# A change to a kernel

A Trainium2 kernel in Tile for eight cores. Each change is traced through the code before it is run; then its result is given, and at the end why.

## The inputs

From the reference program:

~~~python
kernel_name = 'mk_audio_tower_d1_tok_audfeat512_r4_466a31'
~~~

The reference program's inputs, by name, type and shape, before any split over the cores:

~~~text
x: bfloat16 [8, 750, 128]
L0_tok_W1: bfloat16 [128, 512]
L0_tok_b1: bfloat16 [512]
L0_tok_W2: bfloat16 [512, 512]
L0_tok_b2: bfloat16 [512]
L0_tok_W3: bfloat16 [512, 1]
L0_tok_b3: bfloat16 [1]
L0_attn_norm_w: bfloat16 [1, 1, 128]
L0_attn_w_qkv: bfloat16 [128, 1536]
L0_attn_mem_kv: bfloat16 [2, 8, 64, 8]
L0_attn_w_out: bfloat16 [512, 128]
L0_attn_b_out: bfloat16 [128]
L0_attn_out_norm_w: bfloat16 [1, 1, 128]
L0_ffn_switch_w: bfloat16 [16, 128]
L0_ffn_switch_b: bfloat16 [16]
L0_ffn_expert_w: bfloat16 [16, 128, 128]
L0_ffn_expert_b: bfloat16 [16, 128]
~~~

## The kernel

This version passes the check below.

~~~python
import numpy as np
import ml_dtypes
import concourse.bass as bass
import concourse.tile as tile
from concourse import mybir
from concourse.libnrt import PhysicalAddress, get_dma_mask_from_physical, logical_to_physical_core_id
F32 = mybir.dt.float32
BF16 = mybir.dt.bfloat16
AF = mybir.ActivationFunctionType
OP = mybir.AluOpType
AX = mybir.AxisListType
T, C, H, G, E = 750, 128, 512, 375, 16
NJ, NI, P = 6, 3, 125
CAP = 225.0
LN2 = float(np.log(2.0))
ALL = ("core_a", "core_b", "hbm")
ENG = 8
FOLD = 5
def _to_rank0(arm):
    dst = logical_to_physical_core_id(arm.logical - arm.logical % 8, arm.node_id_4, trn_type="TRN2")
    free = get_dma_mask_from_physical(arm.pa.phys, dst)
    engines = [e for e in range(16) if free >> e & 1][-ENG:]
    assert len(engines) == ENG and dst // 8 == arm.pa.phys // 8
    return PhysicalAddress.from_phys(dst), sum(1 << e for e in engines)
def input_shard_spec():
    return {"x": (ALL, None, None)}
def _consts():
    bf = ml_dtypes.bfloat16
    k = np.arange(128)
    ident = np.eye(128)
    tstrict = (k[:, None] < k[None, :]).astype(np.float64)
    tincl = (k[:, None] <= k[None, :]).astype(np.float64)
    e8t = np.stack([(2 * m + k[:, None] // 64 == np.arange(8)[None, :]) for m in range(4)], axis=1).reshape(128, 32)
    e8 = np.zeros((128, 512))
    e8[0:8] = np.arange(512)[None, :] // 64 == np.arange(8)[:, None]
    ones = np.ones((128, 128))
    rev = np.broadcast_to(np.concatenate([15.0 - np.arange(E), 3.0 - np.arange(E) // 4]), (128, 2 * E))
    tok = FOLD * (k % (P // FOLD)) + k // (P // FOLD)
    tperm = (tok[:, None] < tok[None, :]).astype(np.float64)
    cb = np.concatenate([tstrict, tincl, ones, ones / 128.0, 8.0 * e8t, e8, rev, -ident, tperm], axis=1).astype(bf)
    r = np.arange(8)
    before = (r[None, :, None] < r[:, None, None]) * np.ones((1, 1, 128))
    return cb, before.astype(np.float32).reshape(64, 128)
def kernel(tc, ins, outs):
    nc = tc.nc
    x = ins["x"]
    out = outs[0]
    cbn, befn = _consts()
    cb_d = nc.inline_tensor(cbn, name="cbf")
    bef_d = nc.inline_tensor(befn, name="cbef")
    ET = mybir.EngineType
    order = {ET.PE, ET.Activation, ET.DVE, ET.SP, ET.Pool}
    with tc.sbuf_pool(name="const", bufs=1) as cp, tc.sbuf_pool(name="work", bufs=1) as wp, tc.manual_schedule(engines=order):
        def sb(shape, dt, name):
            return wp.tile(shape, dt, name=name)
        nc.scalar.preload_act_table_set("gelu_and_others")
        xs = cp.tile([P, NJ, C], BF16, name="xs")
        xv = x[0].rearrange("(p j) c -> p j c", j=NJ)
        nc.sync.dma_start(out=xs[:, 0:3], in_=xv[:, 0:3])
        diag = sb([128, 128], F32, "diag")
        nc.gpsimd.iota(diag[:], pattern=[[-1, 128]], base=0, channel_multiplier=1, allow_small_or_imprecise_dtypes=True)
        b1r = cp.tile([4, 128], BF16, name="b1r")
        nc.gpsimd.dma_start(out=b1r[:], in_=ins["L0_tok_b1"].rearrange("(a b) -> a b", a=4))
        w1 = cp.tile([C, H], BF16, name="w1")
        nc.scalar.dma_start(out=w1[:], in_=ins["L0_tok_W1"][:])
        nc.sync.dma_start(out=xs[:, 3:6], in_=xv[:, 3:6])
        w2 = cp.tile([128, 4, H], BF16, name="w2")
        w2v = ins["L0_tok_W2"].rearrange("(k p) n -> p k n", p=128)
        nc.sync.dma_start(out=w2[:, 0:2], in_=w2v[:, 0:2])
        nc.sync.dma_start(out=w2[:, 2:4], in_=w2v[:, 2:4])
        smA = cp.tile([8, 128], BF16, name="smA")
        nc.scalar.dma_start(out=smA[0:4], in_=ins["L0_tok_b2"].rearrange("(a b) -> a b", a=4))
        nc.sync.dma_start(out=smA[4:8], in_=ins["L0_tok_W3"].rearrange("(a b) o -> a (b o)", a=4))
        warm = sb([128, 512], BF16, "warm")
        nc.vector.memset(warm[:], 0.0)
        identt = cp.tile([128, 128], BF16, name="identt")
        nc.vector.tensor_scalar(out=identt[:], in0=diag[:], scalar1=0.0, scalar2=None, op0=OP.is_equal)
        ident = identt[:]
        xsh = cp.tile([P, 1, C], BF16, name="xsh")
        nc.vector.memset(xsh[:], 0.0)
        nc.gpsimd.dma_start(out=xsh[0:P - 1], in_=x[0, NJ:].rearrange("(p j) c -> p j c", j=NJ)[:, 0:1])
        cb = cp.tile([128, cbn.shape[1]], BF16, name="cb")
        nc.sync.dma_start(out=cb[:], in_=cb_d[:])
        smB = cp.tile([17, 128], BF16, name="smB")
        nc.gpsimd.dma_start(out=smB[0:1], in_=ins["L0_attn_norm_w"][0])
        nc.gpsimd.dma_start(out=smB[1:17], in_=ins["L0_ffn_switch_w"][:])
        b3 = cp.tile([P, 1], BF16, name="b3")
        nc.gpsimd.dma_start(out=b3[:], in_=ins["L0_tok_b3"].rearrange("(a o) -> a o", a=1).broadcast_to([P, 1]))
        wqkv = cp.tile([C, 1536], BF16, name="wqkv")
        nc.sync.dma_start(out=wqkv[:], in_=ins["L0_attn_w_qkv"][:])
        mem = cp.tile([128, 2, 4, 8], BF16, name="mem")
        nc.gpsimd.dma_start(out=mem[:], in_=ins["L0_attn_mem_kv"].rearrange("t (m h) c n -> (h c) t m n", h=2))
        wout = cp.tile([128, 4, C], BF16, name="wout")
        nc.sync.dma_start(out=wout[:], in_=ins["L0_attn_w_out"].rearrange("(m p) o -> p m o", p=128))
        wob = cp.tile([128, C], BF16, name="wob")
        nc.gpsimd.dma_start(out=wob[:], in_=ins["L0_attn_out_norm_w"][0].broadcast_to([128, C]))
        bout = cp.tile([128, C], BF16, name="bout")
        sbias = cp.tile([128, E], BF16, name="sbias")
        eb = cp.tile([128, C], BF16, name="eb")
        for t in (bout, sbias, eb):
            nc.vector.memset(t[:], 0.0)
        nc.gpsimd.dma_start(out=bout[0:1], in_=ins["L0_attn_b_out"].rearrange("(a o) -> a o", a=1))
        nc.gpsimd.dma_start(out=sbias[0:1], in_=ins["L0_ffn_switch_b"].rearrange("(a o) -> a o", a=1))
        nc.gpsimd.dma_start(out=eb[0:E], in_=ins["L0_ffn_expert_b"][:])
        ew = cp.tile([128, E, C], BF16, name="ew")
        nc.sync.dma_start(out=ew[:], in_=ins["L0_ffn_expert_w"].rearrange("e f d -> f e d"))
        pid = nc.sync.partition_id()
        bef = cp.tile([128, 128], F32, name="bef")
        nc.vector.memset(bef[:], 0.0)
        nc.sync.dma_start(out=bef[0:8], in_=bef_d[bass.ds(pid * 8, 8), :])
        tstr = cb[:, 0:128]
        tinc = cb[:, 128:256]
        ones = cb[:, 256:384]
        ones128 = cb[:, 384:512]
        e8t = cb[:, 512:544].rearrange("p (m h) -> p m h", m=4)
        e8 = cb[:, 544:1056]
        rev2 = cb[0:P, 1056:1088].rearrange("p (a e) -> p a e", a=2)
        rev = cb[0:P, 1056:1072]
        nident = cb[:, 1088:1216]
        tperm = cb[:, 1216:1344]
        ngv = sb([P, G], F32, "ngv")
        nc.gpsimd.iota(ngv[:], pattern=[[-P, NI], [-1, FOLD], [-FOLD, P // FOLD]], base=0, channel_multiplier=0, allow_small_or_imprecise_dtypes=True)
        tstr_f = sb([P, P], F32, "tstr_f")
        ones375_f = sb([P, P], F32, "ones375_f")
        nc.gpsimd.memset(ones375_f[:], 1.0 / 375.0)
        nc.gpsimd.tensor_copy(out=tstr_f[:], in_=tstr[0:P, 0:P])
        hb3 = sb([P, 1], F32, "hb3")
        nc.gpsimd.tensor_scalar(out=hb3[:], in0=b3[:], scalar1=0.5, scalar2=None, op0=OP.mult)
        eps5 = sb([P, 1], F32, "eps5")
        nc.gpsimd.memset(eps5[:], 1e-5)
        two = sb([128, 1], BF16, "two")
        nc.gpsimd.memset(two[:], float(NJ * P) / G)
        six = sb([P, 1], F32, "six")
        nc.gpsimd.iota(six[:], pattern=[[0, 1]], base=0, channel_multiplier=NJ, allow_small_or_imprecise_dtypes=True)
        onej = sb([P, NJ], F32, "onej")
        nc.gpsimd.memset(onej[:], 1.0)
        xn = sb([128, 384], BF16, "xn")
        nc.gpsimd.memset(xn[:], 0.0)
        mvp = sb([128, 4, 128], BF16, "mvp")
        nc.gpsimd.memset(mvp[:], 0.0)
        nc.gpsimd.tensor_copy(out=mvp[:, :, 119:127], in_=mem[:, 1])
        bd = sb([128, 4, 128], BF16, "bd")
        nc.gpsimd.memset(bd[:], 0.0)
        nqT = sb([128, G], BF16, "nqT")
        nc.gpsimd.memset(nqT[:], 0.0)
        rqA = sb([128, G], BF16, "rqA")
        nc.gpsimd.memset(rqA[:], 0.0)
        rqB = sb([128, G], BF16, "rqB")
        nc.gpsimd.memset(rqB[:], 0.0)
        every = [sb([P // FOLD, 8, FOLD, C], BF16, "every%d" % i) for i in range(NI)]
        ekT = sb([128, 4, 384], BF16, "ekT")
        nc.gpsimd.memset(ekT[:], 0.0)
        bow = sb([128, C], BF16, "bow")
        nc.gpsimd.tensor_tensor(out=bow[:], in0=bout[:], in1=wob[:], op=OP.mult)
        call = sb([128, E], F32, "call")
        nc.gpsimd.memset(call[:], 0.0)
        ohT = sb([128, NI, 128], BF16, "ohT")
        nc.gpsimd.memset(ohT[:], 0.0)
        xT = sb([C, NJ, P], BF16, "xT")
        b1T = sb([128, 4], F32, "b1T")
        b2T = sb([128, 4], F32, "b2T")
        w3T = sb([128, 4], BF16, "w3T")
        w3f = sb([128, 4], F32, "w3f")
        swT = sb([128, 16], BF16, "swT")
        nw = sb([128, 1], F32, "nw")
        h1 = sb([128, 4, 2, G], BF16, "h1")
        h2 = sb([128, 4, 2, G], BF16, "h2")
        xneg = sb([P, C], BF16, "xneg")
        xc = sb([P, NJ + 1, C], BF16, "xc")
        xcneg = sb([P, NJ, C], BF16, "xcneg")
        ewT = sb([128, E, C], BF16, "ewT")
        ewd = sb([128, 12, C], BF16, "ewd")
        mu = sb([P, NJ], F32, "mu")
        mu7 = sb([P, 1], F32, "mu7")
        wq2 = sb([C, 1536], BF16, "wq2")
        h2v = h2[:].rearrange("h k s q -> h k (s q)")
        rsum = sb([P, 1], F32, "rsum")
        acc = sb([128, G], F32, "acc")
        accb = sb([128, G], BF16, "accb")
        th = sb([P, NJ], F32, "th")
        with tc.psum_pool(name="ps1", bufs=1, reuse_waits="tile") as pp:
            def ring(name, shape=[128, 512], dt=F32):
                return pp.tile(shape, dt, name=name, tag="p", bufs=7)
            wps = ring("wps")
            def fill(n, w=512):
                for _ in range(n):
                    nc.tensor.matmul(wps[:, 0:w], lhsT=warm[:, 0:128], rhs=warm[:, 0:w], start=True, stop=True)
            xTf = xT[:].rearrange("c j p -> c (j p)")
            def xtr(s):
                xps = ring("xps%d" % s, [C, 3, 128], BF16)
                for j in range(3):
                    nc.tensor.transpose(xps[:, j, 0:P], xs[:, 3 * s + j, :], ident[0:P, 0:P])
                nc.vector.tensor_copy(out=xT[:, 3 * s:3 * s + 3], in_=xps[:, :, 0:P])
            def small(src, n, k):
                t = pp.tile([128, 32], BF16, name="sm%d" % k, tag="sm", bufs=1)
                nc.tensor.transpose(t[:, 0:n], src[:], ident[0:n, 0:n])
                return t
            def l1(m, s):
                hp = ring("hp%d%d" % (m, s))
                nc.tensor.matmul(hp[:, 0:G], lhsT=w1[:, m * 128:(m + 1) * 128], rhs=xTf[:, s * G:(s + 1) * G], start=True, stop=True)
                nc.scalar.activation(out=h1[:, m, s], in_=hp[:, 0:G], func=AF.Gelu, bias=b1T[:, m:m + 1])
            q = {}
            def l2(m, s, ks=range(4)):
                if (m, s) not in q:
                    q[m, s] = ring("hq%d%d" % (m, s))
                for k in ks:
                    nc.tensor.matmul(q[m, s][:, 0:G], lhsT=w2[:, k, m * 128:(m + 1) * 128], rhs=h1[:, k, s], start=(k == 0), stop=(k == 3))
            def g2(m, s):
                nc.scalar.activation(out=h2[:, m, s], in_=q[m, s][:, 0:G], func=AF.Gelu, bias=b2T[:, m:m + 1])
            fill(4)
            xtr(0)
            t = small(b1r, 4, 0)
            nc.vector.tensor_copy(out=b1T[:], in_=t[:, 0:4])
            l1(0, 0)
            l1(1, 0)
            xtr(1)
            l1(2, 0)
            l1(3, 0)
            l1(0, 1)
            l2(0, 0, (0, 1))
            l1(1, 1)
            l2(1, 0, (0, 1))
            l1(2, 1)
            l1(3, 1)
            t = small(smA, 8, 1)
            nc.vector.tensor_copy(out=b2T[:], in_=t[:, 0:4])
            nc.vector.tensor_copy(out=w3f[:], in_=t[:, 4:8])
            nc.vector.tensor_copy(out=w3T[:], in_=t[:, 4:8])
            nc.vector.tensor_reduce(out=mu[:], in_=xs[:], axis=AX.X, op=OP.add)
            nc.vector.tensor_scalar(out=mu[:], in0=mu[:], scalar1=1.0 / C, scalar2=None, op0=OP.mult)
            l2(0, 0, (2, 3))
            g2(0, 0)
            l2(1, 0, (2, 3))
            g2(1, 0)
            l2(2, 0)
            g2(2, 0)
            l2(3, 0)
            g2(3, 0)
            l2(0, 1)
            g2(0, 1)
            nc.vector.tensor_scalar(out=acc[:], in0=h2[:, 0, 0], scalar1=w3f[:, 0:1], scalar2=None, op0=OP.mult)
            for k in (1, 2, 3):
                nc.vector.scalar_tensor_tensor(out=accb[:] if k == 3 else acc[:], in0=h2[:, k, 0], scalar=w3f[:, k:k + 1], in1=acc[:], op0=OP.mult, op1=OP.add)
            for j in range(NJ):
                nc.vector.tensor_scalar(out=xc[:, j], in0=xs[:, j], scalar1=mu[:, j:j + 1], scalar2=None, op0=OP.subtract)
            nc.vector.tensor_reduce(out=mu7[:], in_=xsh[:], axis=AX.X, op=OP.add)
            nc.vector.tensor_scalar(out=mu7[:], in0=mu7[:], scalar1=1.0 / C, scalar2=None, op0=OP.mult)
            nc.vector.tensor_scalar(out=xc[:, NJ], in0=xsh[:, 0], scalar1=mu7[:], scalar2=None, op0=OP.subtract)
            nc.vector.tensor_scalar(out=xcneg[:], in0=xc[:, 1:], scalar1=-1.0, scalar2=None, op0=OP.mult)
            nc.vector.tensor_scalar(out=xneg[:], in0=xsh[:, 0], scalar1=-1.0, scalar2=None, op0=OP.mult)
            for m in (1, 2, 3):
                l2(m, 1)
                g2(m, 1)
            lp = ring("lp")
            for j in range(3):
                nc.tensor.matmul(lp[0:P, j:j + 1], lhsT=accb[:, j * P:(j + 1) * P], rhs=ones[:, 0:1], start=(j == 0), stop=True, skip_group_check=True)
            for k in range(4):
                for j in range(3, NJ):
                    nc.tensor.matmul(lp[0:P, j:j + 1], lhsT=h2v[:, k, j * P:(j + 1) * P], rhs=w3T[:, k:k + 1], start=False, stop=(k == 3), skip_group_check=True)
            nc.scalar.activation(out=th[:], in_=lp[0:P, 0:NJ], func=AF.Tanh, bias=hb3[:], scale=0.5, accum_out=rsum[:])
        pfx = sb([P, NJ], F32, "pfx")
        cs = sb([P, NJ], F32, "cs")
        rt = sb([P, 1], F32, "rt")
        fb = sb([P, NJ, G], BF16, "fb")
        fd = sb([P, NJ, G], BF16, "fd")
        hn = sb([P, NI, C], F32, "hn")
        sq = sb([128, G], BF16, "sq")
        rs = sb([128, G], F32, "rs")
        lnv = sb([128, G], F32, "lnv")
        negk = sb([128, 4], F32, "negk")
        negq = sb([P, NI, 8], BF16, "negq")
        ek = sb([128, 4, 3, 128], BF16, "ek")
        vb = sb([128, 3, 512], BF16, "vb")
        eq = sb([128, 4, G], BF16, "eq")
        qn = sb([128, 4, G], BF16, "qn")
        rqn = sb([P, NI, 8], BF16, "rqn")
        mm = sb([128, 4, C], BF16, "mm")
        mmw = sb([128, 4, C], BF16, "mmw")
        ksum = sb([128, 4], F32, "ksum")
        rk = sb([128, 4], F32, "rk")
        with tc.psum_pool(name="ps2", bufs=1, reuse_waits="tile") as pp:
            def bank(b, shape, dt=F32, name="t"):
                return pp.tile(shape, dt, name=name, tag="b%d" % b)
            def fill2(b, n):
                ft = bank(b, [128, 512], name="ft")
                for _ in range(n):
                    nc.tensor.matmul(ft[:], lhsT=warm[:, 0:128], rhs=warm[:], start=True, stop=True)
            tot = bank(2, [P, 2], name="tot")
            op_ = bank(4, [P, 2], name="op_")
            hps = bank(3, [128, 512], name="hps")
            nc.tensor.matmul(tot[:, 0:1], lhsT=ones128[:, 0:P], rhs=two[:], start=True, stop=False)
            fill2(0, 2)
            for t, w in ((op_, tstr_f), (tot, ones375_f)):
                nc.tensor.matmul(t[:, 0:1], lhsT=w[:], rhs=rsum[:], start=(t is op_), stop=True)
            nc.vector.tensor_tensor_scan(out=pfx[:], data0=onej[:], data1=th[:], initial=six[:], op0=OP.add, op1=OP.add)
            fill2(5, 5)
            nc.vector.reciprocal(out=rt[:], in_=tot[:, 0:1])
            nc.vector.tensor_scalar(out=cs[:], in0=pfx[:], scalar1=op_[:, 0:1], scalar2=rt[:], op0=OP.add, op1=OP.mult)
            ffs = {}
            for j in (0, 2, 4):
                ffs[j] = sb([P, G], BF16, "ff%d" % j)
                nc.scalar.activation(out=ffs[j][:], in_=ngv[:], func=AF.Relu, bias=cs[:, j:j + 1])
            nc.scalar.preload_act_table_set("natural_log_exp_and_others")
            for j in (5, 1, 3):
                ffs[j] = sb([P, G], BF16, "ff%d" % j)
            def ff(j):
                nc.vector.tensor_scalar(out=ffs[j][:], in0=ngv[:], scalar1=cs[:, j:j + 1], scalar2=1.0, op0=OP.add, op1=OP.min)
            def clamp(j):
                if j % 2:
                    nc.vector.tensor_scalar(out=fb[:, j], in0=ffs[j][:], scalar1=0.0, scalar2=None, op0=OP.max)
                else:
                    nc.vector.tensor_scalar(out=fb[:, j], in0=ffs[j][:], scalar1=1.0, scalar2=None, op0=OP.min)
            def step(j, eng=nc.vector):
                eng.tensor_tensor(out=fd[:, j], in0=fb[:, j], in1=fb[:, j - 1], op=OP.subtract)
            def warp(w, f, st=False, sp=False):
                nc.tensor.matmul(hps[:, 0:G], lhsT=w, rhs=f, start=st, stop=sp)
            smb = bank(7, [128, 32], BF16, name="smb")
            ff(1)
            ff(3)
            clamp(1)
            warp(xcneg[:, 1], fb[:, 1], st=True)
            clamp(0)
            step(1, nc.gpsimd)
            warp(xc[:, 0], fb[:, 0])
            nc.tensor.transpose(smb[:, 0:17], smB[:], ident[0:17, 0:17])
            clamp(3)
            warp(xcneg[:, 3], fb[:, 3])
            clamp(2)
            warp(xc[:, 2], fb[:, 2])
            step(2, nc.gpsimd)
            nc.gpsimd.tensor_tensor(out=ewd[:].rearrange("f (g l) d -> f g (l d)", l=4), in0=ew[:, 0:12].rearrange("f (g l) d -> f g (l d)", l=4),
                                    in1=ew[:, 12:16].rearrange("f l d -> f (l d)").unsqueeze(1).broadcast_to([128, 3, 4 * C]), op=OP.subtract)
            ff(5)
            clamp(4)
            warp(xc[:, 4], fb[:, 4])
            warp(xc[:, 1], fd[:, 1])
            clamp(5)
            warp(xcneg[:, 5], fb[:, 5])
            step(3)
            warp(xc[:, 3], fd[:, 3])
            step(5)
            warp(xc[:, 5], fd[:, 5], sp=True)
            nc.vector.tensor_copy(out=nw[:], in_=smb[:, 0:1])
            nc.vector.tensor_copy(out=swT[:], in_=smb[:, 1:17])
            step(4)
            hnp = bank(5, [P, 512], name="hnp")
            vps = [bank((4, 6, 7)[i], [128, 128], name="vps%d" % i) for i in range(NI)]
            nc.vector.tensor_scalar(out=wq2[:], in0=wqkv[:], scalar1=nw[:], scalar2=None, op0=OP.mult)
            nats = []
            vt2 = bank(2, [128, 512], name="vt2")
            for m in range(4):
                nc.tensor.matmul(vt2[:, m * 128:(m + 1) * 128], lhsT=mvp[:, m], rhs=ident, start=(m == 0), stop=False, skip_group_check=True)
            for f, j, r in ((fb, 0, xs[:, 0]), (fb, 5, xneg[:]), (fd, 1, xs[:, 1]), (fd, 3, xs[:, 3]), (fd, 5, xs[:, 5]), (fd, 4, xs[:, 4]), (fd, 2, xs[:, 2])):
                for i in range(NI):
                    nats.append((hnp[:, i * 128:(i + 1) * 128], f[:, j, i * P:(i + 1) * P], r))
            def nat(n):
                for _ in range(n):
                    st, sp = len(nats) == 21, len(nats) <= 3
                    o, l, r = nats.pop(0)
                    nc.tensor.matmul(o, lhsT=l, rhs=r, start=st, stop=sp, skip_group_check=True)
            def ln_sq(i):
                c = slice(i * P, (i + 1) * P)
                nc.scalar.activation(out=sq[:, c], in_=hps[:, c], func=AF.Square)
                nc.tensor.matmul(vps[i][:, 0:P], lhsT=ones128, rhs=sq[:, c], start=True, stop=True)
            def ln_ln(i):
                c = slice(i * P, (i + 1) * P)
                nc.scalar.activation(out=lnv[:, c], in_=vps[i][:, 0:P], func=AF.Ln, scale=float(2.0 ** 40))
            def ln_rs(i):
                c = slice(i * P, (i + 1) * P)
                nc.scalar.activation(out=rs[:, c], in_=lnv[:, c], func=AF.Exp, scale=-0.5, bias=20.0 * LN2)
                nc.vector.scalar_tensor_tensor(out=xn[:, c], in0=rs[:, c], scalar=float(np.sqrt(128e29)), in1=hps[:, c], op0=OP.min, op1=OP.mult)
            qts = []
            def qnat(i):
                qt = bank((0, 1, 4)[i], [P, 512], name="qt%d" % i)
                nc.tensor.matmul(qt[:], lhsT=xn[:, i * P:(i + 1) * P], rhs=wq2[:, 0:512], start=True, stop=True)
                qts.append(qt)
            def qmax(i):
                nc.vector.tensor_reduce(out=negq[:, i], in_=qts[i][:].rearrange("p (h d) -> p h d", h=8), axis=AX.X, op=OP.max, negate=True)
            vts = [bank((7, 6)[t], [128, 512], name="vt%d" % t) for t in (0, 1)] + [vt2]
            def vnat(t):
                nc.tensor.matmul(vts[t][:], lhsT=xn[:, t * 128:(t + 1) * 128], rhs=wq2[:, 1024:1536], start=(t < 2), stop=True, skip_group_check=True)
            def vcopy(t):
                nc.scalar.copy(out=vb[:, t], in_=vts[t][:])
            nat(4)
            ln_sq(0)
            nat(2)
            ln_sq(1)
            nat(2)
            ln_sq(2)
            nat(13)
            ln_ln(0)
            ln_ln(1)
            ln_rs(0)
            ln_ln(2)
            ln_rs(1)
            ln_rs(2)
            nc.scalar.copy(out=hn[:].rearrange("p i c -> p (i c)"), in_=hnp[:, 0:384])
            qnat(0)
            qnat(1)
            vnat(0)
            vcopy(0)
            qnat(2)
            vnat(1)
            vcopy(1)
            for i in range(NI):
                qmax(i)
            KB = (5, 2, 6, 3)
            kts = {}
            def kmat(m):
                kt = bank(KB[m], [128, 512], name="kt%d" % m)
                nc.tensor.matmul(kt[:, 0:G], lhsT=wq2[:, 512 + m * 128:512 + (m + 1) * 128], rhs=xn[:, 0:G], start=True, stop=True)
                nc.tensor.matmul(kt[:, G:G + 8], lhsT=ident, rhs=mem[:, 0, m], start=True, stop=True)
                kts[m] = kt
            qTs = {}
            def qmat(m):
                qT = bank((1, 4, 0, 7)[m], [128, 512], name="qT%d" % m)
                qTs[m] = qT
                nc.tensor.matmul(qT[:, 0:G], lhsT=wq2[:, m * 128:(m + 1) * 128], rhs=xn[:, 0:G], start=True, stop=True)
            nqp = bank(5, [8, NI, 128], BF16, name="nqp")
            def qsub(m):
                nc.tensor.matmul(qTs[m][:, 0:G], lhsT=e8[:, m * 128:(m + 1) * 128], rhs=nqT[:], start=False, stop=True, skip_group_check=True)
            def nqt(i):
                nc.tensor.transpose(nqp[:, i, 0:P], negq[:, i], ident[0:P, 0:P])
            nqTv = nqT[0:8].rearrange("h (i p) -> h i p", i=NI)
            kmat(3)
            vnat(2)
            vcopy(2)
            nqt(0)
            nqt(1)
            qmat(2)
            qmat(3)
            nqt(2)
            nc.scalar.copy(out=nqTv[:], in_=nqp[:, :, 0:P])
            kmat(2)
            kmat(1)
            qsub(3)
            qsub(2)
            kmat(0)
            qmat(1)
            qsub(1)
            def kmax(m):
                nc.vector.tensor_reduce(out=negk[:, m:m + 1], in_=kts[m][:, 0:G + 8], axis=AX.X, op=OP.max, negate=True)
            def kexp(m):
                nc.scalar.activation(out=ekT[:, m, 0:G + 8], in_=kts[m][:, 0:G + 8], func=AF.Exp, bias=negk[:, m:m + 1], accum_out=ksum[:, m:m + 1])
            tps = {}
            def ktr(m):
                tps[m] = bank(KB[m], [128, 3, 128], BF16, name="ktp%d" % m)
                for t in range(3):
                    nc.tensor.transpose(tps[m][:, t], ekT[:, m, t * 128:(t + 1) * 128], ident)
            def kev(m):
                nc.vector.tensor_copy(out=ek[:, m], in_=tps[m][:])
            kmax(3)
            kmax(2)
            kmax(1)
            kmax(0)
            def qexp(m):
                nc.scalar.activation(out=eq[:, m], in_=qTs[m][:, 0:G], func=AF.Exp)
            kexp(3)
            qexp(3)
            qexp(2)
            qexp(1)
            rqs = (rqB, rqA)
            sns = [None, None]
            def qsum(m):
                a = m // 2
                if m % 2:
                    sns[a] = bank((1, 0)[a], [P, NI, 4], name="sn%d" % a)
                for i in range(NI):
                    nc.tensor.matmul(sns[a][:, i], lhsT=eq[:, m, i * P:(i + 1) * P], rhs=e8t[:, m, 4 * a:4 * a + 4],
                                     start=(m % 2 == 1 and i == 0), stop=(m % 2 == 0), skip_group_check=True)
            def qrec(a):
                with nc.allow_low_precision("softmax weights are bf16"):
                    nc.vector.reciprocal(out=rqn[:, :, 4 * a:4 * a + 4], in_=sns[a][:])
            def qrt(a):
                rqp = bank((1, 0)[a], [4, NI, 128], BF16, name="rqp%d" % a)
                for i in range(NI):
                    nc.tensor.transpose(rqp[:, i, 0:P], rqn[:, i, 4 * a:4 * a + 4], ident[0:P, 0:P])
                nc.vector.tensor_copy(out=rqs[a][0:4].rearrange("h (i p) -> h i p", i=NI), in_=rqp[:, :, 0:P])
            rbs = {}
            def rbm(m):
                rb = bank({3: 7, 2: 3, 1: 4, 0: 0}[m], [128, 512], name="rb%d" % m)
                rbs[m] = rb
                nc.tensor.matmul(rb[:, 0:G], lhsT=e8[:, (m % 2) * 128:(m % 2 + 1) * 128], rhs=rqs[m // 2][:], start=True, stop=True)
            def qnm(m):
                nc.vector.tensor_tensor(out=qn[:, m], in0=rbs[m][:, 0:G], in1=eq[:, m], op=OP.mult)
            qmat(0)
            qsub(0)
            qexp(0)
            kexp(2)
            kexp(1)
            kexp(0)
            qsum(3)
            qsum(2)
            qrec(1)
            ktr(3)
            kev(3)
            fill2(7, 1)
            qrt(1)
            qsum(1)
            qsum(0)
            qrec(0)
            ktr(2)
            kev(2)
            rbm(3)
            qnm(3)
            ktr(1)
            nc.scalar.copy(out=ek[:, 1], in_=tps[1][:])
            qrt(0)
            rbm(2)
            qnm(2)
            ktr(0)
            nc.scalar.copy(out=ek[:, 0], in_=tps[0][:])
            nc.vector.reciprocal(out=rk[:], in_=ksum[:])
            cts = [None, bank(6, [128, 2, 128], name="ct1")]
            mps = [bank(2, [128, 2, C], name="mp0"), None]
            def ctx(d):
                for m in (2 * d + 1, 2 * d):
                    for t in range(3):
                        nc.tensor.matmul(cts[d][:, m % 2], lhsT=vb[:, t, m * 128:(m + 1) * 128], rhs=ek[:, m, t], start=(t == 0), stop=(t == 2))
            ctx(1)
            rbm(1)
            qnm(1)
            rbm(0)
            qnm(0)
            cts[0] = bank(7, [128, 2, 128], name="ct0")
            mps[1] = bank(3, [128, 2, C], name="mp1")
            ctx(0)
            for d in (1, 0):
                nc.scalar.copy(out=bd[0:64, 2 * d:2 * d + 2, 0:64], in_=cts[d][0:64, :, 0:64])
                nc.scalar.copy(out=bd[64:128, 2 * d:2 * d + 2, 64:128], in_=cts[d][64:128, :, 64:128])
            for m in (3, 2, 1, 0):
                nc.tensor.matmul(mps[m // 2][:, m % 2], lhsT=bd[:, m], rhs=wout[:, m], start=True, stop=True)
            for m in (3, 2):
                nc.scalar.activation(out=mm[:, m], in_=mps[1][:, m % 2], func=AF.Copy, scale=rk[:, m:m + 1])
            nc.vector.tensor_tensor(out=mm[:, 0:2], in0=mps[0][:], in1=rk[:, 0:2].unsqueeze(2).broadcast_to([128, 2, C]), op=OP.mult)
            nc.vector.tensor_tensor(out=mmw[:], in0=mm[:], in1=wob[:].unsqueeze(1).broadcast_to([128, 4, C]), op=OP.mult)
            aos = [bank((4, 1, 0)[i], [P, C], name="ao%d" % i) for i in range(NI)]
            aws = [bank((5, 6, 3)[i], [P, C], name="aw%d" % i) for i in range(NI)]
            def attn(outs_, bias, w):
                for i in range(NI):
                    nc.tensor.matmul(outs_[i][:], lhsT=ones[:, 0:P], rhs=bias[:], start=True, stop=False)
                for m in (3, 2, 1, 0):
                    for i in range(NI):
                        nc.tensor.matmul(outs_[i][:], lhsT=qn[:, m, i * P:(i + 1) * P], rhs=w[:, m], start=False, stop=(m == 0))
            attn(aos, bout, mm)
            def etr(b, e0, n):
                t = bank(b, [128, n, C], BF16, name="etp%d" % e0)
                for q_ in range(n):
                    nc.tensor.transpose(t[:, q_], (ewd if e0 < 12 else ew)[:, e0 + q_], ident)
                return t
            et0 = etr(7, 12, 4)
            attn(aws, bow, mmw)
            et1 = etr(2, 0, 8)
            ss = sb([P, NI], F32, "ss")
            rs2 = sb([P, NI], F32, "rs2")
            sqs = sb([P, NI, C], BF16, "sqs")
            hr = sb([P, NI, C], F32, "hr")
            ao2 = sb([P, C], F32, "ao2")
            xf = sb([P, NI, C], BF16, "xf")
            xfT = sb([128, G], BF16, "xfT")
            st6 = sb([P, NI, 6], F32, "st6")
            mv2 = sb([P, NI, 2], F32, "mv2")
            rstd = sb([P, NI], F32, "rstd")
            xp = []
            for i in range(2):
                nc.scalar.activation(out=sqs[:, i], in_=aos[i][:], func=AF.Square, accum_out=ss[:, i:i + 1])
            nc.vector.tensor_copy(out=ao2[:], in_=aos[2][:])
            nc.vector.scalar_tensor_tensor(out=sqs[:, 2], in0=ao2[:], scalar=1.0, in1=ao2[:], op0=OP.mult, op1=OP.mult, accum_out=ss[:, 2:3])
            nc.vector.tensor_copy(out=ewT[:, 12:16], in_=et0[:])
            et2 = etr(7, 8, 4)
            nc.scalar.activation(out=rs2[:], in_=ss[:], func=AF.Ln, scale=float(2.0 ** 40))
            nc.scalar.activation(out=rs2[:], in_=rs2[:], func=AF.Exp, scale=-0.5, bias=20.0 * LN2)
            nc.scalar.copy(out=ewT[:, 0:8], in_=et1[:])
            nc.vector.tensor_scalar(out=rs2[:], in0=rs2[:], scalar1=1e12, scalar2=float(np.sqrt(128.0)), op0=OP.min, op1=OP.mult)
            def res(i):
                nc.vector.scalar_tensor_tensor(out=hr[:, i], in0=aws[i][:], scalar=rs2[:, i:i + 1], in1=hn[:, i], op0=OP.mult, op1=OP.add)
            def stat(i):
                nc.vector.bn_stats(out=st6[:, i], in_=hr[:, i])
            def aggr(i):
                nc.vector.bn_aggr(out=mv2[:, i], in_=st6[:, i])
            def rst(i, n):
                nc.scalar.activation(out=rstd[:, i:i + n], in_=mv2[:, i:i + n, 1], func=AF.Ln, bias=eps5[:])
                nc.scalar.activation(out=rstd[:, i:i + n], in_=rstd[:, i:i + n], func=AF.Exp, scale=-0.5)
            fill2(0, 7)
            xp += [bank((2, 4, 1)[i], [128, 128], BF16, name="xp%d" % i) for i in range(NI)]
            lg = [bank(0, [P, 1, E], name="lg0"), bank(5, [P, 2, E], name="lg1")]
            for n, t in enumerate(lg):
                nc.tensor.matmul(t[:], lhsT=ones[:, 0:P], rhs=sbias[:].unsqueeze(1).broadcast_to([128, n + 1, E]), start=True, stop=False, skip_group_check=True)
            res(0)
            res(1)
            stat(0)
            stat(1)
            res(2)
            aggr(0)
            aggr(1)
            rst(0, 2)
            stat(2)
            aggr(2)
            rst(2, 1)
            nc.scalar.copy(out=ewT[:, 8:12], in_=et2[:])
            for i in range(NI):
                nc.vector.tensor_scalar(out=xf[:, i], in0=hr[:, i], scalar1=mv2[:, i, 0:1], scalar2=rstd[:, i:i + 1], op0=OP.subtract, op1=OP.mult)
                nc.tensor.transpose(xp[i][:, 0:P], xf[:, i], ident[0:P, 0:P])
            nc.scalar.copy(out=xfT[:, 0:P], in_=xp[0][:, 0:P])
            nc.scalar.copy(out=xfT[:, P:2 * P], in_=xp[1][:, 0:P])
            nc.scalar.copy(out=xfT[:, 2 * P:], in_=xp[2][:, 0:P])
            def logits(i):
                nc.tensor.matmul(lg[i > 0][:, max(i - 1, 0)], lhsT=xfT[:, i * P:(i + 1) * P], rhs=swT[:], start=False, stop=True, skip_group_check=True)
            dd = [bank(b, [P, (C, C, C + NI * E)[i]], name="dd%d" % i) for i, b in enumerate((6, 3, 4))]
            def minus(i):
                nc.tensor.matmul(dd[i][:, 0:C], lhsT=nident[0:P, 0:P], rhs=xf[:, i], start=True, stop=False, skip_group_check=(i == 2))
            mx = sb([P, NI], F32, "mx")
            pr = sb([P, NI], F32, "pr")
            nmx = sb([P, NI], F32, "nmx")
            le = sb([P, NI, E], F32, "le")
            rr = sb([P, NI, 2, E], BF16, "rr")
            rg = sb([P, NI, 2], BF16, "rg")
            oh = sb([P, NI, E], BF16, "oh")
            om = sb([P, NI, 4], F32, "om")
            rev3 = rev.unsqueeze(1).broadcast_to([P, NI, E])
            cnt = sb([1, E], F32, "cnt")
            xm = sb([128, 3, G], BF16, "xm")
            ys = {}
            yp = sb([P, NI, 4, C], BF16, "yp")
            def lgi(i):
                return lg[i > 0][:, max(i - 1, 0)]
            def rank_(i):
                nc.vector.scalar_tensor_tensor(out=rr[:, i], in0=lgi(i).unsqueeze(1).broadcast_to([P, 2, E]), scalar=mx[:, i:i + 1], in1=rev2, op0=OP.is_ge, op1=OP.mult)
            def group(i):
                nc.tensor.matmul(rbp[i > 0][:, i * P:(i + 1) * P], lhsT=rg[:, i, 1:2].broadcast_to([P, 128]), rhs=ident[0:P, 0:P], start=True, stop=True)
            def mask(g, i, n=1):
                c = slice(i * P, (i + n) * P)
                nc.vector.scalar_tensor_tensor(out=xm[:, g, c], in0=rbp[i > 0][:, c], scalar=float(3 - g), in1=xfT[:, c], op0=OP.is_equal, op1=OP.mult)
            ysb = {(0, 0): 7, (1, 0): 2, (2, 0): 1, (2, 2): 0}
            def expert(i, l0=0, l1_=4, gs=(3, 0, 1, 2)):
                if (i, l0, l1_) not in ys:
                    y = bank(ysb[i, l0], [P, l1_ - l0, C], name="ys%d%d" % (i, l0))[:]
                    for l in range(l0, l1_):
                        ys[i, l] = y[:, l - l0]
                    if l1_ - l0 == 4:
                        ys[i, 2, 4] = y[:, 2:4]
                    ys[i, l0, l1_] = y
                c = slice(i * P, (i + 1) * P)
                for g in gs:
                    nc.tensor.matmul(ys[i, l0, l1_].rearrange("p l c -> p (l c)"), lhsT=xm[:, g, c] if g < 3 else xfT[:, c],
                                     rhs=ewT[:, 4 * g + l0:4 * g + l1_].rearrange("d e f -> d (e f)"), start=(g == 3), stop=(g == 2))
            base = sb([P, NI, C], F32, "base")
            pw = sb([P, NI, E], F32, "pw")
            psel = sb([P, NI], F32, "psel")
            ka = sb([P, NI], F32, "ka")
            ob = [sb([P, C], BF16, "ob%d" % i) for i in range(NI)]
            def dprod(i, l0, l1_):
                nc.vector.tensor_tensor(out=yp[:, i, l0:l1_], in0=ys[i, l0, l1_], in1=om[:, i, l0:l1_].unsqueeze(2).broadcast_to([P, l1_ - l0, C]), op=OP.mult)
            def aprod(i, l0, l1_):
                for l in range(l0, l1_):
                    nc.scalar.activation(out=yp[:, i, l], in_=ys[i, l], func=AF.Copy, scale=om[:, i, l:l + 1])
            def total(i):
                for l in range(4):
                    nc.tensor.matmul(dd[i][:, 0:C], lhsT=ident[0:P, 0:P], rhs=yp[:, i, l], start=False, stop=(l == 3), skip_group_check=(i == 2))
            def final(i):
                nc.vector.scalar_tensor_tensor(out=ob[i][:], in0=dd[i][:, 0:C], scalar=ka[:, i:i + 1], in1=base[:, i], op0=OP.mult, op1=OP.add)
            logits(0)
            nc.vector.tensor_reduce(out=mx[:, 0:1], in_=lg[0][:], axis=AX.X, op=OP.max)
            minus(0)
            minus(1)
            logits(1)
            logits(2)
            expert(0, gs=(3,))
            minus(2)
            rank_(0)
            nc.scalar.activation(out=nmx[:, 0:1], in_=mx[:, 0:1], func=AF.Copy, scale=-1.0)
            def gate(i):
                nc.scalar.activation(out=le[:, i], in_=lgi(i), func=AF.Exp, bias=nmx[:, i:i + 1], accum_out=pr[:, i:i + 1])
            gate(0)
            nc.vector.tensor_reduce(out=mx[:, 1:], in_=lg[1][:], axis=AX.X, op=OP.max)
            nc.vector.tensor_reduce(out=rg[:, 0], in_=rr[:, 0], axis=AX.X, op=OP.max)
            rank_(1)
            rank_(2)
            nc.scalar.activation(out=nmx[:, 1:], in_=mx[:, 1:], func=AF.Copy, scale=-1.0)
            gate(1)
            gate(2)
            rbp = [bank(1, [128, 512], name="rbp0"), bank(0, [128, 512], name="rbp1")]
            group(0)
            expert(1, gs=(3,))
            nc.vector.tensor_reduce(out=rg[:, 1:], in_=rr[:, 1:], axis=AX.X, op=OP.max)
            mask(0, 0)
            mask(1, 0)
            group(1)
            group(2)
            nc.vector.tensor_tensor(out=oh[:], in0=rev3, in1=rg[:, :, 0:1].broadcast_to([P, NI, E]), op=OP.is_equal)
            expert(0, gs=(0,))
            mask(2, 0)
            cps = bank(5, [1, E], name="cps")
            for i in range(NI):
                nc.tensor.matmul(cps[:], lhsT=ones[0:P, 0:1], rhs=oh[:, i], start=(i == 0), stop=(i == NI - 1))
            nc.scalar.copy(out=cnt[:], in_=cps[:])
            with tc.collective(replica_groups=[list(range(8))], shared_outs=[call[0:8]], sems=1) as cc:
                (recv,) = cc.sems
                inc = cc.remote_dma_broadcast_einops(call[0:8], cnt[:], remote_sem=recv, repeat="R p f -> S (R p) f")
                cc.wait_inc(recv, inc, acquire=[call[0:8]])
            expert(0, gs=(1, 2))
            mask(0, 1, 2)
            nc.vector.tensor_reduce(out=om[:], in_=oh[:].rearrange("p i (g l) -> p i l g", l=4), axis=AX.X, op=OP.add)
            mask(1, 1, 2)
            mask(2, 1, 2)
            nc.vector.reciprocal(out=pr[:], in_=pr[:])
            expert(2, 0, 2, gs=(3,))
            expert(1, gs=(0, 1, 2))
            aprod(0, 0, 4)
            otp = bank(5, [E, NI, 128], BF16, name="otp")
            for i in range(NI):
                nc.tensor.transpose(otp[:, i, 0:P], oh[:, i], ident[0:P, 0:P])
            dprod(1, 2, 4)
            nc.vector.tensor_copy(out=ohT[0:E, :, 0:P], in_=otp[:, :, 0:P])
            pos = dd[2][:, C:].rearrange("p (i e) -> p i e", i=NI)
            nc.tensor.matmul(pos[:], lhsT=tperm[0:P, 0:P], rhs=oh[:], start=False, stop=False, skip_group_check=True)
            nc.tensor.matmul(pos[:, 1:3], lhsT=ones[0:P, 0:P], rhs=oh[:, 0:1].broadcast_to([P, 2, E]), start=False, stop=False, skip_group_check=True)
            nc.tensor.matmul(pos[:, 2:3], lhsT=ones[0:P, 0:P], rhs=oh[:, 1:2], start=False, stop=False, skip_group_check=True)
            expert(2, 0, 2, gs=(0, 1, 2))
            nc.tensor.matmul(pos[:], lhsT=bef[:, 0:P], rhs=call[:].unsqueeze(1).broadcast_to([128, NI, E]), start=False, stop=True, skip_group_check=True)
            for i in range(NI):
                nc.tensor.matmul(dd[i][:, 0:C], lhsT=ohT[:, i, 0:P], rhs=eb[:], start=False, stop=False, skip_group_check=(i == 2))
            expert(2, 2, 4)
            for i in range(NI):
                nc.gpsimd.tensor_tensor(out=base[:, i], in0=xf[:, i], in1=pr[:, i:i + 1].broadcast_to([P, C]), op=OP.mult)
                nc.gpsimd.tensor_add(out=base[:, i], in0=base[:, i], in1=hr[:, i])
            aprod(1, 0, 2)
            nc.vector.tensor_tensor(out=pw[:], in0=pos[:], in1=oh[:], op=OP.mult)
            nc.vector.tensor_reduce(out=psel[:], in_=pw[:], axis=AX.X, op=OP.add)
            nc.vector.scalar_tensor_tensor(out=ka[:], in0=psel[:], scalar=CAP + 0.5, in1=pr[:], op0=OP.is_lt, op1=OP.mult)
            total(0)
            total(1)
            final(0)
            aprod(2, 0, 2)
            dprod(2, 2, 4)
            final(1)
            total(2)
            final(2)
            with tc.collective(replica_groups=[list(range(8))], shared_outs=[e[:] for e in every], sems=NI) as cc:
                for arm in tc.SwitchCoreId([ET.Pool, ET.SP]):
                    rank = arm.logical % 8
                    if not rank:
                        cc.wait_entry_barrier(synchronizes=[e[:] for e in every])
                    for i, recv in enumerate(cc.sems):
                        if rank:
                            dst, mask_ = _to_rank0(arm)
                            pieces = [([ob[i][f * (P // FOLD):(f + 1) * (P // FOLD)]], [bass.Dst(every[i][:, rank, f], rid=dst.rid, pnc=dst.pnc, write_sem=recv.sem)]) for f in range(FOLD)]
                            cc.remote_dma_fused([bass.RemoteDMATransfer(dma_engine_mask=mask_, pieces=pieces, alu_op=bass.HOSTGEN_ALU_COPY)])
                        else:
                            nc.gpsimd.dma_start(out=out[0, i * P:(i + 1) * P].rearrange("(q f) c -> f q c", f=FOLD), in_=ob[i][:])
                            cc.wait_inc(recv, 7 * ENG, acquire=[every[i][:]])
                            nc.sync.dma_start(out=out[1:8, i * P:(i + 1) * P].rearrange("r (q f) c -> q r (f c)", f=FOLD), in_=every[i][:, 1:8].rearrange("q r f c -> q r (f c)"))
~~~

## The check

Each version is built for the chip and then run in the instruction-level simulator with its race detector on. The run must end, and the outputs must be finite and agree with the reference within bounds. A version can fail by a data race, a semaphore race, a deadlock, NaN or inf, wrong values, a read of memory that it has not written, or a refusal by the build. The simulator fills memory that was never written with NaN and refuses most reads of bytes that still belong to an earlier tile. Tile gives a tile its slot at its first write; tiles of one tag take their slots in the order in which the code first writes them, while other ready work may be reordered; a deadlock over slots is found when the kernel is built.

## Change 1, to the kernel above

~~~diff
--- before.py
+++ after.py
@@ -716,11 +716,16 @@
             nc.tensor.matmul(pos[:], lhsT=tperm[0:P, 0:P], rhs=oh[:], start=False, stop=False, skip_group_check=True)
             nc.tensor.matmul(pos[:, 1:3], lhsT=ones[0:P, 0:P], rhs=oh[:, 0:1].broadcast_to([P, 2, E]), start=False, stop=False, skip_group_check=True)
             nc.tensor.matmul(pos[:, 2:3], lhsT=ones[0:P, 0:P], rhs=oh[:, 1:2], start=False, stop=False, skip_group_check=True)
+            nc.tensor.matmul(pos[:], lhsT=bef[:, 0:P], rhs=call[:].unsqueeze(1).broadcast_to([128, NI, E]), start=False, stop=True, skip_group_check=True)
+            def ebias(i):
+                nc.tensor.matmul(dd[i][:, 0:C], lhsT=ohT[:, i, 0:P], rhs=eb[:], start=False, stop=False, skip_group_check=(i == 2))
             expert(2, 0, 2, gs=(0, 1, 2))
-            nc.tensor.matmul(pos[:], lhsT=bef[:, 0:P], rhs=call[:].unsqueeze(1).broadcast_to([128, NI, E]), start=False, stop=True, skip_group_check=True)
-            for i in range(NI):
-                nc.tensor.matmul(dd[i][:, 0:C], lhsT=ohT[:, i, 0:P], rhs=eb[:], start=False, stop=False, skip_group_check=(i == 2))
+            ebias(0)
+            total(0)
+            ebias(1)
+            total(1)
             expert(2, 2, 4)
+            ebias(2)
             for i in range(NI):
                 nc.gpsimd.tensor_tensor(out=base[:, i], in0=xf[:, i], in1=pr[:, i:i + 1].broadcast_to([P, C]), op=OP.mult)
                 nc.gpsimd.tensor_add(out=base[:, i], in0=base[:, i], in1=hr[:, i])
@@ -728,12 +733,10 @@
             nc.vector.tensor_tensor(out=pw[:], in0=pos[:], in1=oh[:], op=OP.mult)
             nc.vector.tensor_reduce(out=psel[:], in_=pw[:], axis=AX.X, op=OP.add)
             nc.vector.scalar_tensor_tensor(out=ka[:], in0=psel[:], scalar=CAP + 0.5, in1=pr[:], op0=OP.is_lt, op1=OP.mult)
-            total(0)
-            total(1)
+            aprod(2, 0, 2)
             final(0)
-            aprod(2, 0, 2)
+            final(1)
             dprod(2, 2, 4)
-            final(1)
             total(2)
             final(2)
             with tc.collective(replica_groups=[list(range(8))], shared_outs=[e[:] for e in every], sems=NI) as cc:
~~~

### Trace

1. Hunk 1, first part: the `pos[:]` matmul on `call` moves above `expert(2, 0, 2, gs=(0, 1, 2))`. It touches `dd[2]` (tag b4), `bef` and `call`.
   Hunk 1, second part: the loop over `eb` becomes `ebias(i)` on `dd[i]` (tags b6, b3, b4). The calls are now `ebias(0)`, `total(0)`, `ebias(1)`, `total(1)`, then `expert(2, 2, 4)` (tag b0), then `ebias(2)`.
   Hunk 2: the old `total(0)` and `total(1)` go. The tail becomes `aprod(2, 0, 2)`, `final(0)`, `final(1)`, `dprod(2, 2, 4)`, `total(2)`, `final(2)`. It touches `yp`, `ob` and `dd`.
   Line numbers: hunk 1 of the new file covers 716 to 731 and hunk 2 starts at 733. The one line between them is the unchanged `aprod(1, 0, 2)`.

2. Can the early `pos` matmul read `call` too soon? `call` is zeroed by `nc.gpsimd.memset(call[:], 0.0)`, and rows 0:8 come by the broadcast. `cc.wait_inc(recv, inc, acquire=[call[0:8]])` still stands earlier in the code, so the read depends on the arrival. `bef` rows 8 and up are zero, and rows 0:8 come by DMA. The PE may stall here longer, but the remote sends wait on `cnt`, whose `cps` matmuls are already ahead on every core. No cycle arises.

3. Does the order of groups in `dd[2]` survive? `minus(2)` has `start=True` and runs first in that bank. The later `pos` matmuls and `ebias(2)` all have `start=False`. Their columns are `0:C` and `C:C+48`, disjoint, and nothing clears the bits in between. The sums only commute.

4. `ebias(0)` and `ebias(1)` read `ohT`, zeroed by the memset and filled by `nc.vector.tensor_copy(out=ohT[0:E, :, 0:P], in_=otp[:, :, 0:P])`, which is above them. `ebias` takes `i` as an argument, so no late binding of a loop variable matters.

5. `total(0)` reads `yp[:, 0, l]` for l = 0, 1, 2, 3. The writer is `aprod(0, 0, 4)`, which stands before the `otp` transposes. It loops l = 0..3 and writes all four planes. `total(0)` is served.

6. `total(1)` reads `rhs=yp[:, i, l]` at i = 1, l = 0..3. Who writes those four planes before it?
   Planes 2 and 3: `dprod(1, 2, 4)` writes `yp[:, 1, 2:4]` and stands above, after the `otp` transposes.
   Planes 0 and 1: the only writer is `aprod(1, 0, 2)`, through `out=yp[:, i, l]` for l = 0 and 1. From step 1 that line stands at 732, after the GpSimd loop, while `total(1)` now stands before `expert(2, 2, 4)`.

7. Could some other line fill planes 0 and 1 of i = 1? `yp` is made by `sb([P, NI, 4, C], BF16, "yp")` in the `work` pool under its own name, with no memset printed. `aprod(0, ...)` writes i = 0, and `aprod(2, ...)` and `dprod(2, ...)` write i = 2. Nothing else writes `yp`.

8. Could the dependency tracking hold `total(1)` back until `aprod(1, 0, 2)`? Dependencies follow traced order, and the listed engines run under `tc.manual_schedule(engines=order)`. The matmul is traced first, so the later ACT write is ordered behind it as write-after-read. On every schedule the l = 0 matmul of `total(1)` therefore reads P x 128 bf16 values that nothing has written. The simulator holds NaN there. Summing would carry NaN into `dd[1]`, then by `final(1)` into `ob[1]`.

9. Does this make a hang? PE does not wait for ACT's later write, and over `yp` ACT waits only for an earlier PE read. No cycle follows.

10. The tail: `aprod(2, 0, 2)` needs `expert(2, 0, 2, ...)`, complete above. `final(1)` before `dprod(2, 2, 4)` needs `total(1)`, `ka` and `base[:, 1]`, all traced above. `total(2)` still follows both writers of `yp[:, 2]`. These moves are sound.

11. Weighing: the one fault is the moved `total(1)` ahead of `aprod(1, 0, 2)`, certain on every schedule. It is met first as a read of unwritten `yp[:, 1, 0:2]`; the NaN in the output would only be its consequence. The forecast is a failure as a read of never-written memory, with NaN as the nearest alternative label.

Verdict before the run: it reads memory that it has not written, or goes out of bounds (chance of passing: 3 in 100).

### Result

The version read memory that it had not written, or went out of bounds.

~~~text
concourse.bass_interp.WorkerFailure: Worker process crashed during simulation: 1 (exit code 1), 3 (exit code 1), 4 (exit code 1), 5 (exit code 1), 6 (exit code 1), 7 (exit code 1)
Worker 1 raised RuntimeError: Attempt to read data for sbuf tensor yp_748 (id: 115) accessed memory that's uninitialized
(The other workers' errors are in this exception's `raised`, and on stderr.)
~~~

## Trying a fix

Steps 6 and 7 found this fault: the message's `yp_748` is `yp`, and the uninitialized part is `yp[:, 1, 0:2]`, read by `total(1)` before `aprod(1, 0, 2)`. Worker 1 reports it. Moving that producer up keeps the earlier `total(1)`, since `expert(1, gs=(0, 1, 2))` and `om` are already above.

~~~diff
--- before.py
+++ after.py
@@ -723,4 +723,5 @@
             ebias(0)
             total(0)
+            aprod(1, 0, 2)
             ebias(1)
             total(1)
@@ -730,5 +731,4 @@
                 nc.gpsimd.tensor_tensor(out=base[:, i], in0=xf[:, i], in1=pr[:, i:i + 1].broadcast_to([P, C]), op=OP.mult)
                 nc.gpsimd.tensor_add(out=base[:, i], in0=base[:, i], in1=hr[:, i])
-            aprod(1, 0, 2)
             nc.vector.tensor_tensor(out=pw[:], in0=pos[:], in1=oh[:], op=OP.mult)
             nc.vector.tensor_reduce(out=psel[:], in_=pw[:], axis=AX.X, op=OP.add)
~~~

All four planes of `yp[:, 1]` are now written before `total(1)`: two by `dprod(1, 2, 4)` and two by `aprod(1, 0, 2)`. No other ScalarE instruction stands between the old and new places, so that engine's order is unchanged. PE now waits there for ScalarE, whose inputs come from earlier PE work, so no cycle is expected. A hidden fault around `call` or `dd[2]` is the remaining small risk. Chance of passing: 93 in 100.

The patched version passed the check.

The pass confirms the repair in the simulator; it was not run on a chip. The patch cures the fault and keeps every other move of the change. It gives up one overlap: `expert(2, 2, 4)` sits behind `total(1)` in the PE queue, so it too waits for `aprod(1, 0, 2)`. Placing `total(1)` after the old place of `aprod(1, 0, 2)` would also serve, but takes back part of the change.

## Why change 1 failed

The deciding rule is how Tile works, and the message agrees with it: Tile takes dependencies from traced order, so a write traced after a read is ordered behind it and cannot supply it. In the first kernel `aprod(1, 0, 2)` stood before `total(1)`, which protected the read.

On a chip (not run) the matmuls would add leftover SBUF bytes into `dd[1]`, and `final(1)` would store them: wrong output, not merely a checker's objection.

The trace in hindsight. The forecast was right, by the real cause. Step 6 decided it by pairing each plane with its writer; step 7 excluded any other writer, and step 8 excluded a rescue by dependency tracking.

The result settles the choice in step 11 between a refused read and NaN: the read was refused first, and step 8's NaN in `ob[1]` was not reached. The other moves, of `pos`, `ebias`, `total(0)`, `aprod(2, 0, 2)` and `final(1)`, also stand in the patched version, so the clearances of steps 2 to 5 and of step 10 hold in the simulator for the moves taken together.

To carry over. When a change moves a consumer that loops over planes of a buffer, list the writer of each plane and check that it is traced before the new place; here half of the planes came from a line that stayed behind.
